# Rescheduling the convolution tail: windows sized per band, window loads split between two DMA queues, the first planes moved to the vector engine, and later gating

A Trainium2 kernel in raw Bass, reviewed for correctness before it was run.

## The reference

~~~python
import numpy as np
import jax
import jax.numpy as jnp
def _softmax(x, axis=-1):
    return jax.nn.softmax(x, axis=axis)
def _gelu(x):
    return jax.nn.gelu(x, approximate=True)
def _silu(x):
    return jax.nn.silu(x)
def _sigmoid(x):
    return jax.nn.sigmoid(x)
def _layernorm(x, axis=-1, eps=1e-05):
    m = jnp.mean(x, axis=axis, keepdims=True)
    v = jnp.var(x, axis=axis, keepdims=True)
    return (x - m) / jnp.sqrt(v + eps)
def _scatter_add(tgt, idx, src, axis=0):
    return tgt.at[idx].add(src)
def _segment_sum(src, seg, n):
    return jax.ops.segment_sum(src, seg, n)
kernel_name = 'mk_conv_seq_d2_conv_nchw32_r4_3a845d'
def setup_inputs(seed: int=0):
    np.random.seed(seed)
    _w = jnp.asarray
    def _rec_inputs():
        import jax
        import jax.numpy as jnp
        _gk = jax.random.key(seed)
        x = 7.22e-05 + 1 * jax.random.normal(jax.random.fold_in(_gk, 1), (16, 32, 32, 32), jnp.float32)
        return x
    x = _rec_inputs()
    def _L0_conv_setup():
        import jax, jax.numpy as jnp
        import numpy as np
        B, C, H, W = (16, 32, 32, 32)
        K = 8
        HP, WP = (H // K, W // K)
        P = HP * WP
        key = jax.random.key(seed)
        k1, k2 = jax.random.split(key)
        x = jax.random.normal(k1, (B, C, H, W), dtype=jnp.float32)
        g_weight = jax.random.normal(k2, (C * P, C * P), dtype=jnp.float32) * (1.0 / np.sqrt(C * P))
        return {'x': x, 'g_weight': g_weight}
    _L0_conv_all = _L0_conv_setup()
    _L0_conv_in = {k: v for k, v in _L0_conv_all.items() if k in ('g_weight',)}
    del _L0_conv_all
    def _L1_conv_setup():
        import jax, jax.numpy as jnp
        import numpy as np
        from jax import lax
        SHIFTS = (1, 3)
        DN = ('NCHW', 'OIHW', 'NCHW')
        def _diff_kernels(C):
            w1 = np.array([[[-1, 0, 0], [0, 1, 0], [0, 0, 0]], [[0, -1, 0], [0, 1, 0], [0, 0, 0]], [[0, 0, -1], [0, 1, 0], [0, 0, 0]], [[0, 0, 0], [-1, 1, 0], [0, 0, 0]]], dtype=np.float32)
            w1 = w1.reshape(4, 1, 3, 3)
            w2 = w1[:, :, ::-1, ::-1].copy()
            k1 = jnp.asarray(np.tile(w1, (C, 1, 1, 1)))
            k2 = jnp.asarray(np.tile(w2, (C, 1, 1, 1)))
            return (k1, k2)
        def _dwconv(x, w, dilation, groups):
            return lax.conv_general_dilated(x, w, window_strides=(1, 1), padding='SAME', rhs_dilation=(dilation, dilation), feature_group_count=groups, dimension_numbers=DN)
        def _spatial_attention(cen):
            B, C, H, W = cen.shape
            k1, k2 = _diff_kernels(C)
            outs = []
            for shift in SHIFTS:
                o1 = _dwconv(cen, k1, shift, C)
                o2 = _dwconv(cen, k2, shift, C)
                prod = (o1 * o2).reshape(B, C, 4, H, W)
                outs.append(jnp.min(prod, axis=2))
            out = jnp.stack(outs, axis=-1)
            return jnp.max(out, axis=-1) + jnp.mean(out, axis=-1)
        key = jax.random.key(seed)
        k1, k2, k3 = jax.random.split(key, 3)
        B, C, H, W = (8, 32, 64, 64)
        cen = jax.random.normal(k1, (B, C, H, W), dtype=jnp.float32)
        mask = jnp.ones((B, 1, H, W), dtype=jnp.float32)
        dw_weight = jax.random.normal(k2, (C, 1, 3, 3), dtype=jnp.float32) * 0.1
        pw_weight = jax.random.normal(k3, (C, C, 1, 1), dtype=jnp.float32) * 0.1
        return {'cen': cen, 'mask': mask, 'dw_weight': dw_weight, 'pw_weight': pw_weight}
    _L1_conv_all = _L1_conv_setup()
    _L1_conv_in = {k: v for k, v in _L1_conv_all.items() if k in ('mask', 'dw_weight', 'pw_weight')}
    del _L1_conv_all
    return {'x': x, 'L0_conv_g_weight': _L0_conv_in['g_weight'], 'L1_conv_mask': _L1_conv_in['mask'], 'L1_conv_dw_weight': _L1_conv_in['dw_weight'], 'L1_conv_pw_weight': _L1_conv_in['pw_weight']}
def reference(x, L0_conv_g_weight, L1_conv_mask, L1_conv_dw_weight, L1_conv_pw_weight):
    import jax
    import jax.numpy as jnp
    def _L0_conv_ref(x, g_weight):
        import jax, jax.numpy as jnp
        import numpy as np
        B, C, H, W = (16, 32, 32, 32)
        K = 8
        HP, WP = (H // K, W // K)
        P = HP * WP
        n, c, Hh, Ww = x.shape
        k = K
        hp, wp = (Hh // k, Ww // k)
        p = hp * wp
        residual = x
        xp = x.reshape(n, c, hp, k, wp, k).transpose(0, 1, 2, 4, 3, 5)
        xf = xp.reshape(n, c * p, k, k)
        out = jnp.einsum('oi,nikj->nokj', g_weight, xf)
        out = out.reshape(n, c, hp, wp, k, k).transpose(0, 1, 2, 4, 3, 5).reshape(n, c, Hh, Ww)
        return out + residual
    def _L1_conv_ref(cen, mask, dw_weight, pw_weight):
        import jax, jax.numpy as jnp
        import numpy as np
        from jax import lax
        SHIFTS = (1, 3)
        DN = ('NCHW', 'OIHW', 'NCHW')
        def _diff_kernels(C):
            w1 = np.array([[[-1, 0, 0], [0, 1, 0], [0, 0, 0]], [[0, -1, 0], [0, 1, 0], [0, 0, 0]], [[0, 0, -1], [0, 1, 0], [0, 0, 0]], [[0, 0, 0], [-1, 1, 0], [0, 0, 0]]], dtype=np.float32)
            w1 = w1.reshape(4, 1, 3, 3)
            w2 = w1[:, :, ::-1, ::-1].copy()
            k1 = jnp.asarray(np.tile(w1, (C, 1, 1, 1)))
            k2 = jnp.asarray(np.tile(w2, (C, 1, 1, 1)))
            return (k1, k2)
        def _dwconv(x, w, dilation, groups):
            return lax.conv_general_dilated(x, w, window_strides=(1, 1), padding='SAME', rhs_dilation=(dilation, dilation), feature_group_count=groups, dimension_numbers=DN)
        def _spatial_attention(cen):
            B, C, H, W = cen.shape
            k1, k2 = _diff_kernels(C)
            outs = []
            for shift in SHIFTS:
                o1 = _dwconv(cen, k1, shift, C)
                o2 = _dwconv(cen, k2, shift, C)
                prod = (o1 * o2).reshape(B, C, 4, H, W)
                outs.append(jnp.min(prod, axis=2))
            out = jnp.stack(outs, axis=-1)
            return jnp.max(out, axis=-1) + jnp.mean(out, axis=-1)
        C = cen.shape[1]
        out = lax.stop_gradient(_spatial_attention(cen))
        g = _dwconv(out, dw_weight, 1, C)
        g = lax.conv_general_dilated(g, pw_weight, (1, 1), 'SAME', dimension_numbers=DN)
        out_mask = jax.nn.sigmoid(g)
        return cen * out_mask + cen
    def _gn(v, G=16, eps=1e-05):
        B_, C_, H_, W_ = v.shape
        g = v.reshape(B_, G, C_ // G, H_, W_)
        m = jnp.mean(g, axis=(2, 3, 4), keepdims=True)
        s = jnp.var(g, axis=(2, 3, 4), keepdims=True)
        return ((g - m) / jnp.sqrt(s + eps)).reshape(v.shape)
    def _ln_c(v, eps=1e-06):
        m = jnp.mean(v, axis=1, keepdims=True)
        s = jnp.var(v, axis=1, keepdims=True)
        return (v - m) / jnp.sqrt(s + eps)
    def _ln_t(v, eps=1e-05):
        m = jnp.mean(v, axis=-1, keepdims=True)
        s = jnp.var(v, axis=-1, keepdims=True)
        return (v - m) / jnp.sqrt(s + eps)
    def _to_tokens(v):
        B_, C_, H_, W_ = v.shape
        return v.reshape(B_, C_, H_ * W_).transpose(0, 2, 1)
    def _from_tokens(t, like):
        B_, C_, H_, W_ = like.shape
        return t.transpose(0, 2, 1).reshape(B_, C_, H_, W_)
    x = _L0_conv_ref(x, L0_conv_g_weight)
    x = _L1_conv_ref(x, L1_conv_mask, L1_conv_dw_weight, L1_conv_pw_weight)
    return x
_drawn_inputs = setup_inputs
def setup_inputs(seed=0):
    import zlib
    import numpy as np
    out = dict(_drawn_inputs(seed))
    spreads = {}
    factors = {}
    for name, (base, spread) in spreads.items():
        noise = np.random.default_rng([zlib.crc32(name.encode()), seed]).standard_normal(out[name].shape)
        drawn = base * np.exp(spread * noise) if base else spread * noise
        out[name] = jnp.asarray(drawn.astype(out[name].dtype))
    for name, factor in factors.items():
        out[name] = (out[name] * factor).astype(out[name].dtype)
    return out
~~~

## The kernel before

This version passed the check below.

~~~python
import concourse.bass as bass
from concourse import mybir
from contextlib import ExitStack
def build(nc, x, g_weight, dw_weight, pw_weight, out):
    f32 = mybir.dt.float32
    ALU = mybir.AluOpType
    ACT = mybir.ActivationFunctionType
    N, C, H, W = x.shape
    QUADS = 4
    P = QUADS * C
    G = N // QUADS
    K = 8
    HP, WP = H // K, W // K
    BANK = 512
    PAD = 3
    CW = W + 2 * PAD
    AW = W + 2
    TAPS = 3
    SHIFTS = (1, 3)
    DIRS = ((1, 1), (1, 0), (1, -1), (0, 1))
    ND = len(DIRS)
    PLANES = [(s * dy, s * dx) for s in SHIFTS for dy, dx in DIRS]
    NP = len(PLANES)
    SLOT = (0, 1, 2, 0, 1, 1, 0, 2)
    SLOTS = 3
    T = HP + 1
    S_ROWS = [(max(0, K * t - PAD), min(H, K * (t + 1) - PAD)) for t in range(T)]
    V_ROWS = [(max(0, K * t - PAD - 1), min(H, K * (t + 1) - PAD - 1)) for t in range(T)]
    V_ROWS[T - 1] = (V_ROWS[T - 1][0], H)
    gw_v = g_weight.rearrange("(o w) i -> o (w i)", w=WP)
    x_v = x.rearrange("n c (h k) x -> (c h) n (k x)", h=HP)
    dw_v = dw_weight.rearrange("c one i j -> c i (one j)")
    pw_v = pw_weight.rearrange("o c a b -> o (c a b)")
    out_v = out.rearrange("(g q) c y x -> (q c) g (y x)", q=QUADS)
    with ExitStack() as ctx:
        def sb(name, shape):
            return ctx.enter_context(nc.sbuf_tensor(name, shape, f32))
        def sem(name):
            return ctx.enter_context(nc.semaphore(name))
        early = sb("early", [P, N * K * W + 2 * WP * C * HP * WP])
        x_sb = early[:, 0:N * K * W].rearrange("p (n f) -> p n f", n=N)
        w_at = N * K * W
        w_sb = early[:, w_at:w_at + WP * C * HP * WP].rearrange("p (m i k) -> p m k i", m=WP, k=WP)
        wt_at = w_at + WP * C * HP * WP
        wT = early[:, wt_at:wt_at + WP * WP * P].rearrange("p (k m o) -> p k m o", k=WP, m=WP)
        wT_h = early[:, wt_at:wt_at + WP * WP * P].rearrange("p (k m c h) -> p k m h c", k=WP, m=WP, h=HP)
        window = early[0:TAPS * C, 0:QUADS * G * K * AW].rearrange("p (q g f) -> p q g f", q=QUADS, g=G)
        stage = [early[:, wt_at + i * G * K * W:wt_at + (i + 1) * G * K * W] for i in range(2)]
        cen = sb("cen", [P, G, H + 2 * PAD, CW])
        att = sb("att", [P, G, H + 2, AW])
        u = [sb(f"u{j}", [P, G, (H if dy else K) + dy, W + abs(dx)]) for j, (dy, dx) in enumerate(PLANES)]
        m1 = sb("m1", [P, G * K * W])
        m3 = sb("m3", [P, G * K * W])
        eye = sb("eye", [P, (2 * WP - 1) * P])
        pw_sb = sb("pw_sb", [C, TAPS, C])
        dw_sb = sb("dw_sb", [TAPS * C, TAPS])
        wc = sb("wc", [TAPS * C, TAPS, C])
        slots = ctx.enter_context(nc.psum_tensor("slots", [P, SLOTS * 2 * BANK], f32))
        acc = ctx.enter_context(nc.psum_tensor("acc", [P, 2 * BANK], f32))
        w_loaded = sem("w_loaded")
        x_loaded = sem("x_loaded")
        taps_loaded = sem("taps_loaded")
        window_loaded = sem("window_loaded")
        stored = [sem("stored_0"), sem("stored_1")]
        eye_zeroed = sem("eye_zeroed")
        eye_ready = sem("eye_ready")
        cen_padded = sem("cen_padded")
        att_padded = sem("att_padded")
        w_turned = sem("w_turned")
        wT_ready = sem("wT_ready")
        pw_repeated = sem("pw_repeated")
        pw_turned = sem("pw_turned")
        wc_ready = sem("wc_ready")
        mixed = sem("mixed")
        cen_ready = sem("cen_ready")
        u_ready = sem("u_ready")
        u_copied = sem("u_copied")
        multiplied = sem("multiplied")
        compared = sem("compared")
        weighed = sem("weighed")
        att_ready = sem("att_ready")
        convolved = sem("convolved")
        sigmoid_ready = sem("sigmoid_ready")
        gate_ready = sem("gate_ready")
        gated = sem("gated")
        def rows(t):
            return S_ROWS[t][1] - S_ROWS[t][0]
        def u_new(j, t):
            dy = PLANES[j][0]
            r0, r1 = S_ROWS[t]
            return (r0 + (dy if t else 0), r1 + dy)
        def u_rows(j, r0, r1, col, t):
            base = 0 if PLANES[j][0] else S_ROWS[t][0]
            return u[j][:, :, r0 - base:r1 - base, col:col + W]
        def here(j, t):
            return u_rows(j, *S_ROWS[t], max(0, -PLANES[j][1]), t)
        def ahead(j, t):
            dy, dx = PLANES[j]
            r0, r1 = S_ROWS[t]
            return u_rows(j, r0 + dy, r1 + dy, max(0, dx), t)
        def packed(ap, n_rows):
            return ap[:, 0:G * n_rows * W].rearrange("p (g y x) -> p g y x", g=G, x=W)
        def slot(j, t):
            return slots[:, SLOT[j] * 2 * BANK:SLOT[j] * 2 * BANK + G * rows(t) * W]
        def slot_px(j, t):
            return slot(j, t).rearrange("p (g y x) -> p g y x", g=G, x=W)
        def n_compared(j, t):
            return NP * t - 2 * t + (ND - 1) * (j // ND) + j % ND
        def wait_slot(eng, j, t):
            before = [i for i in range(j) if SLOT[i] == SLOT[j]]
            if not before and t == 0:
                eng.wait_ge(wc_ready, 1)
                return
            i, t = (before[-1], t) if before else (max(i for i in range(NP) if SLOT[i] == SLOT[j]), t - 1)
            if i == NP - 1:
                eng.wait_ge(att_ready, t + 1)
            elif i % ND == 0:
                eng.wait_ge(multiplied, NP * t + i + 1)
            else:
                eng.wait_ge(compared, n_compared(i, t))
        block = ctx.enter_context(nc.Block())
        @block.sync
        def _(sp):
            sp.dma_start(early[:, w_at:wt_at], gw_v).then_inc(w_loaded, 16)
            sp.dma_start(x_sb, x_v).then_inc(x_loaded, 16)
            sp.dma_start(pw_sb[:, 0, :], pw_v).then_inc(taps_loaded, 16)
            for i in range(TAPS):
                sp.dma_start(dw_sb[C * i:C * (i + 1), :], dw_v[:, i, :]).then_inc(taps_loaded, 16)
            def store(t):
                r0, r1 = V_ROWS[t]
                sp.wait_ge(gated, t + 1)
                sp.dma_start(out_v[:, :, r0 * W:r1 * W],
                             stage[t % 2][:, 0:G * (r1 - r0) * W].rearrange("p (g f) -> p g f", g=G)
                             ).then_inc(stored[t % 2], 16)
            sp.wait_ge(att_padded, 1)
            sp.wait_ge(mixed, 2 * HP)
            for t in range(T):
                if t >= 1:
                    store(t - 1)
                    sp.wait_ge(convolved, t)
                sp.wait_ge(att_ready, t + 1)
                r0, r1 = V_ROWS[t]
                for i in range(TAPS):
                    for q in range(QUADS):
                        sp.dma_start(
                            window[C * i:C * (i + 1), q, :, 0:(r1 - r0) * AW],
                            att[C * q:C * (q + 1), :, r0 + i:r1 + i, :].rearrange("p g y x -> p g (y x)"),
                        ).then_inc(window_loaded, 16)
            store(T - 1)
            sp.wait_ge(stored[0], 16 * ((T + 1) // 2))
            sp.wait_ge(stored[1], 16 * (T // 2))
        @block.gpsimd
        def _(pool):
            nc.gpsimd.memset(eye[:], 0.0).then_inc(eye_zeroed, 1)
            pool.wait_ge(eye_zeroed, 1)
            mid = eye[:, (WP - 1) * P:WP * P]
            nc.gpsimd.affine_select(out=mid, in_=mid, compare_op=ALU.not_equal, fill=1.0, base=0,
                                    pattern=[[-1, P]], channel_multiplier=1).then_inc(eye_ready, 1)
            for edge in (att[:, :, 0, :], att[:, :, H + 1, :], att[:, :, 1:H + 1, 0], att[:, :, 1:H + 1, W + 1]):
                last = nc.gpsimd.memset(edge, 0.0)
            last.then_inc(att_padded, 1)
            pool.wait_ge(cen_padded, 1)
            for t in range(T):
                pool.wait_ge(cen_ready, min(2 * HP, 2 * (t + 1)))
                for j, (dy, dx) in enumerate(PLANES):
                    r0, r1 = u_new(j, t)
                    left = min(0, dx)
                    wide = W + abs(dx)
                    if dy == 0 and t >= 1:
                        pool.wait_ge(multiplied, NP * (t - 1) + j + 1)
                    base = 0 if dy else S_ROWS[t][0]
                    nc.gpsimd.tensor_tensor(
                        u[j][:, :, r0 - base:r1 - base, :],
                        cen[:, :, PAD + r0:PAD + r1, PAD + left:PAD + left + wide],
                        cen[:, :, PAD + r0 - dy:PAD + r1 - dy, PAD + left - dx:PAD + left - dx + wide],
                        ALU.subtract).then_inc(u_ready, 1)
        @block.scalar
        def _(act):
            def move_mixed(half):
                h = half // 2
                if half == 0:
                    act.wait_ge(cen_padded, 1)
                act.wait_ge(mixed, half + 1)
                for w in (2 * (half % 2), 2 * (half % 2) + 1):
                    last = nc.scalar.activation(
                        cen[:, :, PAD + K * h:PAD + K * (h + 1), PAD + K * w:PAD + K * (w + 1)],
                        acc[:, w * G * K * K:(w + 1) * G * K * K].rearrange("p (g y x) -> p g y x", g=G, x=K),
                        ACT.Copy)
                last.then_inc(cen_ready, 1)
            def copy_ahead(j, t):
                act.wait_ge(u_ready, NP * t + j + 1)
                wait_slot(act, j, t)
                nc.scalar.activation(slot_px(j, t), ahead(j, t), ACT.Copy).then_inc(u_copied, 1)
            def gate(t):
                n = G * (V_ROWS[t][1] - V_ROWS[t][0]) * W
                act.wait_ge(convolved, t + 1)
                nc.scalar.activation(acc[:, 0:n], acc[:, 0:n], ACT.Sigmoid).then_inc(sigmoid_ready, 1)
                act.wait_ge(sigmoid_ready, t + 1)
                nc.scalar.activation(acc[:, 0:n], acc[:, 0:n], ACT.Copy, bias=1.0).then_inc(gate_ready, 1)
            between = {0: {3: 2, 5: 3}, 1: {1: 4, 3: 5, 5: 6, 6: 7}}
            move_mixed(0)
            move_mixed(1)
            for t in range(T):
                for j in range(NP):
                    copy_ahead(j, t)
                    if j in between.get(t, {}):
                        move_mixed(between[t][j])
                if 1 <= t < T - 1:
                    gate(t - 1)
            gate(T - 2)
            gate(T - 1)
        @block.vector
        def _(dve):
            for edge in (cen[:, :, 0:PAD, :], cen[:, :, PAD + H:, :],
                         cen[:, :, PAD:PAD + H, 0:PAD], cen[:, :, PAD:PAD + H, PAD + W:]):
                last = nc.vector.memset(edge, 0.0)
            last.then_inc(cen_padded, 1)
            dve.wait_ge(eye_ready, 1)
            for k in range(WP):
                dve.wait_ge(w_turned, k + 1)
                nc.vector.tensor_tensor(
                    wT[:, k].rearrange("p m o -> p (m o)"), slots[:, k * BANK:(k + 1) * BANK],
                    eye[:, (WP - 1 - k) * P:(2 * WP - 1 - k) * P], ALU.add).then_inc(wT_ready, 1)
            dve.wait_ge(taps_loaded, 16 * (1 + TAPS))
            for i in range(1, TAPS):
                nc.vector.tensor_copy(pw_sb[:, i, :], pw_sb[:, 0, :]).then_inc(pw_repeated, 1)
            dve.wait_ge(pw_turned, 1)
            for i in range(TAPS):
                last = nc.vector.tensor_scalar(wc[:, i, :], slots[0:TAPS * C, 4 * BANK:4 * BANK + C],
                                               dw_sb[:, i:i + 1], -0.5, ALU.mult, ALU.mult)
            last.then_inc(wc_ready, 1)
            def multiply(j, t):
                dve.wait_ge(u_copied, NP * t + j + 1)
                if j % ND == 0:
                    m = (m1, m3)[j // ND]
                    nc.vector.tensor_tensor(packed(m, rows(t)), slot_px(j, t), here(j, t),
                                            ALU.mult).then_inc(multiplied, 1)
                else:
                    nc.vector.tensor_tensor(slot_px(j, t), slot_px(j, t), here(j, t),
                                            ALU.mult).then_inc(multiplied, 1)
            def compare(j, t, done):
                n = G * rows(t) * W
                m = (m1, m3)[j // ND]
                dve.wait_ge(multiplied, done)
                if j % ND > 1:
                    dve.wait_ge(compared, n_compared(j, t) - 1)
                dst = slot(j, t) if j == NP - 1 else m[:, 0:n]
                nc.vector.tensor_tensor(dst, slot(j, t), m[:, 0:n], ALU.max).then_inc(compared, 1)
            def finish(t):
                r0, r1 = V_ROWS[t]
                dve.wait_ge(gate_ready, t + 1)
                if t >= 2:
                    dve.wait_ge(stored[t % 2], 16 * (t // 2))
                nc.vector.tensor_tensor(packed(stage[t % 2], r1 - r0), packed(acc, r1 - r0),
                                        cen[:, :, PAD + r0:PAD + r1, PAD:PAD + W],
                                        ALU.mult).then_inc(gated, 1)
            for t in range(T):
                for what, j in (("m", 0), ("m", 1), ("m", 2), ("x", 1), ("m", 3), ("x", 2), ("m", 4), ("x", 3),
                                ("m", 5), ("m", 6), ("x", 5), ("m", 7), ("x", 6), ("x", 7)):
                    if what == "m":
                        multiply(j, t)
                    else:
                        compare(j, t, NP * t + j + 1)
                n = G * rows(t) * W
                dve.wait_ge(compared, n_compared(NP - 1, t))
                nc.vector.scalar_tensor_tensor(m3[:, 0:n], m1[:, 0:n], 3.0, slot(NP - 1, t), ALU.mult,
                                               ALU.add).then_inc(weighed, 1)
                nc.vector.scalar_tensor_tensor(slot(NP - 1, t), slot(NP - 1, t), 3.0, m1[:, 0:n], ALU.mult,
                                               ALU.add).then_inc(weighed, 1)
                if 1 <= t < T - 1:
                    finish(t - 1)
                r0, r1 = S_ROWS[t]
                dve.wait_ge(weighed, 2 * (t + 1))
                nc.vector.tensor_tensor(att[:, :, 1 + r0:1 + r1, 1:1 + W], slot_px(NP - 1, t),
                                        packed(m3, rows(t)), ALU.min).then_inc(att_ready, 1)
            finish(T - 2)
            finish(T - 1)
        @block.tensor
        def _(pe):
            pe.wait_ge(eye_ready, 1)
            pe.wait_ge(w_loaded, 16)
            ident = eye[:, (WP - 1) * P:WP * P]
            for k in range(WP):
                for m in range(WP):
                    at = (k * WP + m) * P
                    last = nc.tensor.transpose(slots[:, at:at + P], w_sb[:, m, k], ident)
                last.then_inc(w_turned, 1)
            pe.wait_ge(pw_repeated, TAPS - 1)
            nc.tensor.transpose(slots[0:TAPS * C, 4 * BANK:4 * BANK + C],
                                pw_sb[:].rearrange("p i c -> p (i c)"), ident[0:C, 0:C]).then_inc(pw_turned, 1)
            pe.wait_ge(wT_ready, WP)
            pe.wait_ge(x_loaded, 16)
            x_q = early[:, 0:N * K * W].rearrange("p (g q k w j) -> p q w g k j", g=G, q=QUADS, k=K, w=WP)
            for h in range(HP):
                for w in range(WP):
                    half = 2 * h + w // 2
                    if w % 2 == 0 and half >= 2:
                        pe.wait_ge(cen_ready, half - 1)
                    for k in range(WP):
                        for q in range(QUADS):
                            last = nc.tensor.matmul(
                                acc[C * q:C * (q + 1), w * G * K * K:(w + 1) * G * K * K],
                                wT_h[:, k, w, h], x_q[:, q, k],
                                start=k == 0, stop=k == WP - 1)
                    if w % 2:
                        last.then_inc(mixed, 1)
            pe.wait_ge(wc_ready, 1)
            pe.wait_ge(cen_ready, 2 * HP)
            for t in range(T):
                n_rows = V_ROWS[t][1] - V_ROWS[t][0]
                n_img = BANK // (n_rows * W)
                if t >= 1:
                    pe.wait_ge(gated, t)
                pe.wait_ge(window_loaded, 16 * TAPS * QUADS * (t + 1))
                for b in range(G // n_img):
                    for i in range(TAPS):
                        for q in range(QUADS):
                            src = window[:, q, b * n_img:(b + 1) * n_img, 0:n_rows * AW].rearrange(
                                "p g (y x) -> p g y x", x=AW)[:, :, :, i:i + W]
                            last = nc.tensor.matmul(acc[C * q:C * (q + 1), b * BANK:(b + 1) * BANK],
                                                    wc[:, i, :], src, start=i == 0, stop=i == TAPS - 1)
                last.then_inc(convolved, 1)
_INS = ['x', 'L0_conv_g_weight', 'L1_conv_dw_weight', 'L1_conv_pw_weight']
_OUTS = [((16, 32, 32, 32), 'float32')]
def kernel(**inputs):
    import numpy as _np
    import concourse.bacc as _bacc
    from concourse import mybir as _mybir
    from concourse.bass_utils import run_bass_kernel_spmd as _run
    nc = _bacc.Bacc("TRN2", target_bir_lowering=False, num_devices=1)
    arrays, args = {}, []
    for name in _INS:
        a = _np.ascontiguousarray(inputs[name])
        arrays[f"in_{name}_dram"] = a
        args.append(nc.dram_tensor(f"in_{name}_dram", a.shape, _mybir.dt.from_np(a.dtype), kind="ExternalInput").ap())
    for i, (shape, dtype) in enumerate(_OUTS):
        dt = _mybir.dt.from_np(_np.dtype(dtype))
        args.append(nc.dram_tensor(f"out_{i}_dram", shape, dt, kind="ExternalOutput").ap())
    build(nc, *args)
    r = _run(nc, [arrays], core_ids=[0])
    return r.results[0]["out_0_dram"]
~~~

## The change

The change shortens the critical path of the second convolution. The first two difference planes of band 0 are computed on the vector engine so that the pipeline starts sooner. The sigmoid gate and the final multiply for a band run two bands later, so neither engine stalls on the convolution. Window loads go ahead of the stores. For the last two bands they are shared between the sync and gpsimd queues, and the last band gets its own window space so that its load need not wait for the previous convolution.

~~~diff
--- before.py
+++ after.py
@@ -23,8 +23,10 @@
     NP = len(PLANES)
     SLOT = (0, 1, 2, 0, 1, 1, 0, 2)
     SLOTS = 3
     T = HP + 1
+    POOL_FROM = T - 2
+    DVE_PLANES = 2
     S_ROWS = [(max(0, K * t - PAD), min(H, K * (t + 1) - PAD)) for t in range(T)]
     V_ROWS = [(max(0, K * t - PAD - 1), min(H, K * (t + 1) - PAD - 1)) for t in range(T)]
     V_ROWS[T - 1] = (V_ROWS[T - 1][0], H)
     gw_v = g_weight.rearrange("(o w) i -> o (w i)", w=WP)
@@ -36,17 +38,21 @@
         def sb(name, shape):
             return ctx.enter_context(nc.sbuf_tensor(name, shape, f32))
         def sem(name):
             return ctx.enter_context(nc.semaphore(name))
-        early = sb("early", [P, N * K * W + 2 * WP * C * HP * WP])
+        in_window = [QUADS * G * (v1 - v0) * AW for v0, v1 in V_ROWS]
+        window_at = [0] * (T - 1) + [max(in_window)]
+        stage_at = max(window_at[-1] + in_window[-1], N * K * W + WP * C * HP * WP)
+        early = sb("early", [P, stage_at + 2 * G * K * W])
         x_sb = early[:, 0:N * K * W].rearrange("p (n f) -> p n f", n=N)
         w_at = N * K * W
         w_sb = early[:, w_at:w_at + WP * C * HP * WP].rearrange("p (m i k) -> p m k i", m=WP, k=WP)
         wt_at = w_at + WP * C * HP * WP
         wT = early[:, wt_at:wt_at + WP * WP * P].rearrange("p (k m o) -> p k m o", k=WP, m=WP)
         wT_h = early[:, wt_at:wt_at + WP * WP * P].rearrange("p (k m c h) -> p k m h c", k=WP, m=WP, h=HP)
-        window = early[0:TAPS * C, 0:QUADS * G * K * AW].rearrange("p (q g f) -> p q g f", q=QUADS, g=G)
-        stage = [early[:, wt_at + i * G * K * W:wt_at + (i + 1) * G * K * W] for i in range(2)]
+        window = [early[0:TAPS * C, at:at + n].rearrange("p (q g f) -> p q g f", q=QUADS, g=G)
+                  for at, n in zip(window_at, in_window)]
+        stage = [early[:, stage_at + i * G * K * W:stage_at + (i + 1) * G * K * W] for i in range(2)]
         cen = sb("cen", [P, G, H + 2 * PAD, CW])
         att = sb("att", [P, G, H + 2, AW])
         u = [sb(f"u{j}", [P, G, (H if dy else K) + dy, W + abs(dx)]) for j, (dy, dx) in enumerate(PLANES)]
         m1 = sb("m1", [P, G * K * W])
@@ -60,8 +66,9 @@
         w_loaded = sem("w_loaded")
         x_loaded = sem("x_loaded")
         taps_loaded = sem("taps_loaded")
         window_loaded = sem("window_loaded")
+        window_loaded_pool = sem("window_loaded_pool")
         stored = [sem("stored_0"), sem("stored_1")]
         eye_zeroed = sem("eye_zeroed")
         eye_ready = sem("eye_ready")
         cen_padded = sem("cen_padded")
@@ -73,8 +80,9 @@
         wc_ready = sem("wc_ready")
         mixed = sem("mixed")
         cen_ready = sem("cen_ready")
         u_ready = sem("u_ready")
+        u_ready_dve = sem("u_ready_dve")
         u_copied = sem("u_copied")
         multiplied = sem("multiplied")
         compared = sem("compared")
         weighed = sem("weighed")
@@ -91,8 +99,17 @@
             return (r0 + (dy if t else 0), r1 + dy)
         def u_rows(j, r0, r1, col, t):
             base = 0 if PLANES[j][0] else S_ROWS[t][0]
             return u[j][:, :, r0 - base:r1 - base, col:col + W]
+        def subtract(eng, j, t):
+            dy, dx = PLANES[j]
+            r0, r1 = u_new(j, t)
+            left, wide = PAD + min(0, dx), W + abs(dx)
+            base = 0 if dy else S_ROWS[t][0]
+            return eng.tensor_tensor(
+                u[j][:, :, r0 - base:r1 - base, :],
+                cen[:, :, PAD + r0:PAD + r1, left:left + wide],
+                cen[:, :, PAD + r0 - dy:PAD + r1 - dy, left - dx:left - dx + wide], ALU.subtract)
         def here(j, t):
             return u_rows(j, *S_ROWS[t], max(0, -PLANES[j][1]), t)
         def ahead(j, t):
             dy, dx = PLANES[j]
@@ -117,8 +134,16 @@
             elif i % ND == 0:
                 eng.wait_ge(multiplied, NP * t + i + 1)
             else:
                 eng.wait_ge(compared, n_compared(i, t))
+        def shift(eng, t, quads, loaded):
+            r0, r1 = V_ROWS[t]
+            for q in quads:
+                for i in range(TAPS):
+                    eng.dma_start(
+                        window[t][C * i:C * (i + 1), q],
+                        att[C * q:C * (q + 1), :, r0 + i:r1 + i, :].rearrange("p g y x -> p g (y x)"),
+                    ).then_inc(loaded, 16)
         block = ctx.enter_context(nc.Block())
         @block.sync
         def _(sp):
             sp.dma_start(early[:, w_at:wt_at], gw_v).then_inc(w_loaded, 16)
@@ -134,19 +159,14 @@
                              ).then_inc(stored[t % 2], 16)
             sp.wait_ge(att_padded, 1)
             sp.wait_ge(mixed, 2 * HP)
             for t in range(T):
+                if 1 <= t < T - 1:
+                    sp.wait_ge(convolved, t)
+                sp.wait_ge(att_ready, t + 1)
+                shift(sp, t, range(QUADS if t < POOL_FROM else QUADS // 2), window_loaded)
                 if t >= 1:
                     store(t - 1)
-                    sp.wait_ge(convolved, t)
-                sp.wait_ge(att_ready, t + 1)
-                r0, r1 = V_ROWS[t]
-                for i in range(TAPS):
-                    for q in range(QUADS):
-                        sp.dma_start(
-                            window[C * i:C * (i + 1), q, :, 0:(r1 - r0) * AW],
-                            att[C * q:C * (q + 1), :, r0 + i:r1 + i, :].rearrange("p g y x -> p g (y x)"),
-                        ).then_inc(window_loaded, 16)
             store(T - 1)
             sp.wait_ge(stored[0], 16 * ((T + 1) // 2))
             sp.wait_ge(stored[1], 16 * (T // 2))
         @block.gpsimd
@@ -161,20 +181,16 @@
             last.then_inc(att_padded, 1)
             pool.wait_ge(cen_padded, 1)
             for t in range(T):
                 pool.wait_ge(cen_ready, min(2 * HP, 2 * (t + 1)))
-                for j, (dy, dx) in enumerate(PLANES):
-                    r0, r1 = u_new(j, t)
-                    left = min(0, dx)
-                    wide = W + abs(dx)
-                    if dy == 0 and t >= 1:
+                for j in range(DVE_PLANES if t == 0 else 0, NP):
+                    if PLANES[j][0] == 0 and t >= 1:
                         pool.wait_ge(multiplied, NP * (t - 1) + j + 1)
-                    base = 0 if dy else S_ROWS[t][0]
-                    nc.gpsimd.tensor_tensor(
-                        u[j][:, :, r0 - base:r1 - base, :],
-                        cen[:, :, PAD + r0:PAD + r1, PAD + left:PAD + left + wide],
-                        cen[:, :, PAD + r0 - dy:PAD + r1 - dy, PAD + left - dx:PAD + left - dx + wide],
-                        ALU.subtract).then_inc(u_ready, 1)
+                    subtract(nc.gpsimd, j, t).then_inc(u_ready, 1)
+            for t in range(POOL_FROM, T):
+                pool.wait_ge(att_ready, t + 1)
+                pool.wait_ge(convolved, min(t, T - 2))
+                shift(pool, t, range(QUADS // 2, QUADS), window_loaded_pool)
         @block.scalar
         def _(act):
             def move_mixed(half):
                 h = half // 2
@@ -187,27 +203,30 @@
                         acc[:, w * G * K * K:(w + 1) * G * K * K].rearrange("p (g y x) -> p g y x", g=G, x=K),
                         ACT.Copy)
                 last.then_inc(cen_ready, 1)
             def copy_ahead(j, t):
-                act.wait_ge(u_ready, NP * t + j + 1)
+                if t == 0 and j < DVE_PLANES:
+                    act.wait_ge(u_ready_dve, j + 1)
+                else:
+                    act.wait_ge(u_ready, NP * t + j + 1 - DVE_PLANES)
                 wait_slot(act, j, t)
                 nc.scalar.activation(slot_px(j, t), ahead(j, t), ACT.Copy).then_inc(u_copied, 1)
             def gate(t):
                 n = G * (V_ROWS[t][1] - V_ROWS[t][0]) * W
                 act.wait_ge(convolved, t + 1)
                 nc.scalar.activation(acc[:, 0:n], acc[:, 0:n], ACT.Sigmoid).then_inc(sigmoid_ready, 1)
                 act.wait_ge(sigmoid_ready, t + 1)
                 nc.scalar.activation(acc[:, 0:n], acc[:, 0:n], ACT.Copy, bias=1.0).then_inc(gate_ready, 1)
-            between = {0: {3: 2, 5: 3}, 1: {1: 4, 3: 5, 5: 6, 6: 7}}
+            between = {(0, 1): 2, (0, 3): 3, (0, 6): 4, (0, 7): 5, (1, 1): 6, (1, 4): 7}
             move_mixed(0)
             move_mixed(1)
             for t in range(T):
                 for j in range(NP):
                     copy_ahead(j, t)
-                    if j in between.get(t, {}):
-                        move_mixed(between[t][j])
-                if 1 <= t < T - 1:
-                    gate(t - 1)
+                    if (t, j) in between:
+                        move_mixed(between[t, j])
+                    if j == ND - 1 and t >= 2:
+                        gate(t - 2)
             gate(T - 2)
             gate(T - 1)
         @block.vector
         def _(dve):
@@ -253,23 +272,26 @@
                     dve.wait_ge(stored[t % 2], 16 * (t // 2))
                 nc.vector.tensor_tensor(packed(stage[t % 2], r1 - r0), packed(acc, r1 - r0),
                                         cen[:, :, PAD + r0:PAD + r1, PAD:PAD + W],
                                         ALU.mult).then_inc(gated, 1)
+            dve.wait_ge(cen_ready, 2)
+            for j in range(DVE_PLANES):
+                subtract(nc.vector, j, 0).then_inc(u_ready_dve, 1)
             for t in range(T):
                 for what, j in (("m", 0), ("m", 1), ("m", 2), ("x", 1), ("m", 3), ("x", 2), ("m", 4), ("x", 3),
                                 ("m", 5), ("m", 6), ("x", 5), ("m", 7), ("x", 6), ("x", 7)):
                     if what == "m":
                         multiply(j, t)
                     else:
                         compare(j, t, NP * t + j + 1)
+                    if (what, j) == ("x", 2) and t >= 2:
+                        finish(t - 2)
                 n = G * rows(t) * W
                 dve.wait_ge(compared, n_compared(NP - 1, t))
                 nc.vector.scalar_tensor_tensor(m3[:, 0:n], m1[:, 0:n], 3.0, slot(NP - 1, t), ALU.mult,
                                                ALU.add).then_inc(weighed, 1)
                 nc.vector.scalar_tensor_tensor(slot(NP - 1, t), slot(NP - 1, t), 3.0, m1[:, 0:n], ALU.mult,
                                                ALU.add).then_inc(weighed, 1)
-                if 1 <= t < T - 1:
-                    finish(t - 1)
                 r0, r1 = S_ROWS[t]
                 dve.wait_ge(weighed, 2 * (t + 1))
                 nc.vector.tensor_tensor(att[:, :, 1 + r0:1 + r1, 1:1 + W], slot_px(NP - 1, t),
                                         packed(m3, rows(t)), ALU.min).then_inc(att_ready, 1)
@@ -310,13 +332,16 @@
                 n_rows = V_ROWS[t][1] - V_ROWS[t][0]
                 n_img = BANK // (n_rows * W)
                 if t >= 1:
                     pe.wait_ge(gated, t)
-                pe.wait_ge(window_loaded, 16 * TAPS * QUADS * (t + 1))
+                late = max(0, t + 1 - POOL_FROM)
+                pe.wait_ge(window_loaded, 16 * TAPS * (QUADS * (t + 1 - late) + QUADS // 2 * late))
+                if late:
+                    pe.wait_ge(window_loaded_pool, 16 * TAPS * (QUADS // 2) * late)
                 for b in range(G // n_img):
                     for i in range(TAPS):
                         for q in range(QUADS):
-                            src = window[:, q, b * n_img:(b + 1) * n_img, 0:n_rows * AW].rearrange(
+                            src = window[t][:, q, b * n_img:(b + 1) * n_img].rearrange(
                                 "p g (y x) -> p g y x", x=AW)[:, :, :, i:i + W]
                             last = nc.tensor.matmul(acc[C * q:C * (q + 1), b * BANK:(b + 1) * BANK],
                                                     wc[:, i, :], src, start=i == 0, stop=i == TAPS - 1)
                 last.then_inc(convolved, 1)
~~~

## The check

The check is the build for the chip, then a run in the instruction-level simulator with its race detector on. The run must end, and the outputs must be finite and agree with the reference within bounds. The ways it can end:

A. it passes
B. a data race: two accesses to the same memory (SBUF, PSUM or DRAM) that nothing orders, a PSUM bank conflict among them
C. a semaphore race: a wait that different increments can meet, or an increment or clear that is not ordered with a wait and can change what the wait sees
D. deadlock or hang: instructions wait on each other for ever, whether the build finds the cycle, the simulator stops, or the run times out
E. NaN or inf turns up in an output or on the way
F. wrong values: finite, but they differ from the reference by more than the check allows
G. a read of memory that was never written or still holds another tile's data, or an access out of bounds
H. the build refuses the kernel: no space, an operand or instruction that the hardware rules do not allow, or a check of the builder such as low-precision accumulation
I. the chip stops the program with an error

## The review, before the run

**Sizes.** `S_ROWS` has 5, 8, 8, 8, 3 rows and `V_ROWS` has 4, 8, 8, 8, 4. `in_window` is therefore 2176, 4352, 4352, 4352, 2176 floats.
- Windows 0 to 3 lie within 0..4352, window 4 at 4352..6528, and the stages at 6528..8576. They are disjoint where they need to be.
- All SBUF tensors sum to about 206,000 bytes per partition. This fits in 208 KiB.
- DMA shapes match: `[32, 4, rows*34]` on both sides.

**Reuse of `early`.**
- Windows cover `x_sb`, `w_sb` and the head of `wT`. SP waits `mixed >= 8`, and Pool waits `convolved >= 3`, which implies it.
- The stages cover `wT`, but `finish(0)` follows conv(0).
- Windows 1 to 3 are rewritten only after `convolved >= t`, on both queues. Safe.

**`att`.** Band t writes from row 8t-2, while the load of band t-1 reads through row 8t-3. These are disjoint although nothing orders them now. Pool's DMAs see the padded edges through `att_padded`, SP's loads, PE and `convolved`. Safe.

**DVE planes.**
- `cen_ready >= 2` covers band 0 and, through ACT's `cen_padded` wait, the padding.
- Dy=1 needs image rows up to 5, all within band 0.
- `multiply` reads `u` after `u_copied`, which follows `u_ready_dve`.
- `u_ready` starts at plane 2, and `NP * t + j + 1 - DVE_PLANES` matches. Safe.

**Deadlock.**
- The DVE reaches `finish(t-2)` after m0..m3, x1, x2. ACT reaches `gate(t-2)` after copy 3, which needs only m0.
- conv(t-2) needs att(t-2) and `finish(t-3)`, both earlier.
- SP's stores wait only on `finish` calls that do not depend on later loads.
- `between` delivers `cen_ready` 4, 6 and 8 before bands 1, 2 and 3 need them. No cycle.

**PSUM.** `acc` passes PE → ACT → DVE → PE through `convolved`, `gate_ready` and `gated`. `slots` uses other banks and its waits are unchanged. Safe.

**Stores.** `stored[t % 2]` never has two stores in flight around an intermediate wait, because `finish(t)` waits for the older one first.

**Window semaphores.** This place deserves the least trust. The totals add up:
- SP posts 36 DMAs (576) for bands 0 to 2, then 96 each for bands 3 and 4.
- PE waits for 576, 672 and 768.
- Pool posts 96 and 96, and PE waits for 96 and 192.

The totals do not say which DMA supplied an increment. Previously SP waited `convolved >= t` before every later load, so PE had passed its wait for band t-1 before more increments were issued. Now the guard is `if 1 <= t < T - 1`, which skips t=4. Pool uses `min(t, T - 2)`, which is 3 for both of its loads.

Before shift(4), SP waits only on `gated >= 3` (`finish(2)`, depending on conv(2)) and `att_ready >= 5`. The DVE's band 4 depends on `gate(2)`, not on conv(3). Nothing there requires shift(3) to have landed or PE to have passed its 672 wait.

Six band-3 DMAs and six band-4 DMAs can therefore be in flight on `window_loaded` while PE waits for `576 + 96`. Some band-4 completions can supply part of that 96 while a band-3 load is still writing. `window_loaded_pool` has the same flaw: 192 can be outstanding against a wait for 96.

Sharing a queue does not help. The Trainium skill's "DMA: Bandwidth & Descriptors" says completion is not FIFO per issuing engine and asks for one semaphore per in-flight slot. Separate window memory removes the overwrite but not the ambiguous count. Likely simulated timing still gives correct values, so the race detector should be what objects. The remedy is a separate semaphore for band 4 on each queue, or restoring `convolved >= 4`.

**Numerics.** The arithmetic is unchanged.

Chances: A 0.22, B 0.09, C 0.60, D 0.03, E 0.01, F 0.02, G 0.01, H 0.02, I 0.00.

Forecast: C.

## The result

The version failed with a semaphore race.

~~~text
SemaphoreRace: SP (I-116) increments semaphore 103:window_loaded from 672 to 688 and is not ordered after PE (I-952)'s wait for it >= 672, which can be met by SP (I-107) (incremented it to 592), SP (I-108) (incremented it to 608), SP (I-109) (incremented it to 624), SP (I-110) (incremented it to 640), SP (I-111) (incremented it to 656), SP (I-112) (incremented it to 672) and also by SP (I-108) (incremented it to 608), SP (I-109) (incremented it to 624), SP (I-110) (incremented it to 640), SP (I-111) (incremented it to 656), SP (I-112) (incremented it to 672) and this update: on hardware the wait may pass after either.
~~~

## The repair

A later version passed the same check. Against the failing version:

~~~diff
--- before.py
+++ after.py
@@ -66,8 +66,8 @@
         w_loaded = sem("w_loaded")
         x_loaded = sem("x_loaded")
         taps_loaded = sem("taps_loaded")
-        window_loaded = sem("window_loaded")
-        window_loaded_pool = sem("window_loaded_pool")
+        window_loaded = [sem("window_loaded"), sem("last_window_loaded")]
+        window_loaded_pool = [sem("window_loaded_pool"), sem("last_window_loaded_pool")]
         stored = [sem("stored_0"), sem("stored_1")]
         eye_zeroed = sem("eye_zeroed")
         eye_ready = sem("eye_ready")
@@ -135,14 +135,14 @@
                 eng.wait_ge(multiplied, NP * t + i + 1)
             else:
                 eng.wait_ge(compared, n_compared(i, t))
-        def shift(eng, t, quads, loaded):
+        def shift(eng, t, quads, sems):
             r0, r1 = V_ROWS[t]
             for q in quads:
                 for i in range(TAPS):
                     eng.dma_start(
                         window[t][C * i:C * (i + 1), q],
                         att[C * q:C * (q + 1), :, r0 + i:r1 + i, :].rearrange("p g y x -> p g (y x)"),
-                    ).then_inc(loaded, 16)
+                    ).then_inc(sems[t == T - 1], 16)
         block = ctx.enter_context(nc.Block())
         @block.sync
         def _(sp):
@@ -333,10 +333,13 @@
                 n_img = BANK // (n_rows * W)
                 if t >= 1:
                     pe.wait_ge(gated, t)
-                late = max(0, t + 1 - POOL_FROM)
-                pe.wait_ge(window_loaded, 16 * TAPS * (QUADS * (t + 1 - late) + QUADS // 2 * late))
-                if late:
-                    pe.wait_ge(window_loaded_pool, 16 * TAPS * (QUADS // 2) * late)
+                last_t = t == T - 1
+                first = T - 1 if last_t else 0
+                shared = max(0, t + 1 - max(first, POOL_FROM))
+                pe.wait_ge(window_loaded[last_t],
+                           16 * TAPS * (QUADS * (t + 1 - first - shared) + QUADS // 2 * shared))
+                if shared:
+                    pe.wait_ge(window_loaded_pool[last_t], 16 * TAPS * (QUADS // 2) * shared)
                 for b in range(G // n_img):
                     for i in range(TAPS):
                         for q in range(QUADS):
~~~

## Why

**Fault.** Two batches of window loads that can be in flight together count on one semaphore, and a wait for the first batch sits below the total of both.

**Counts on `window_loaded`.** `T` is 5 and `POOL_FROM` is 3.
- Each of bands 0 to 2 posts 12 DMAs of 16 from SP. That is 36 DMAs, or 576.
- Band 3 posts `QUADS // 2` = 2 quadrants × 3 taps = 6 DMAs, taking the value to 672.
- Band 4 posts 6 more, up to 768.

PE's wait before the band-3 convolution has `late` = 1, so it waits for 16·3·(4·3 + 2·1) = 672. This is the wait named as I-952. I-107 to I-112 raise the value to 592 through 672, so they are band 3's six loads. I-116 is the next increment, 672 to 688, the first load of band 4. The three numbers between fit `store(2)`'s wait and DMA and the wait on `att_ready`.

**Missing order.** The earlier version waited `sp.wait_ge(convolved, t)` before every load from band 1 on. For band 4 that meant `convolved >= 4`, so PE had passed its band-3 wait. The new guard `if 1 <= t < T - 1:` skips t = 4.

What remains before I-116 is `gated >= 3` and `att_ready >= 5`. `gated >= 3` comes from `finish(2)`, which rests on conv(2). `att_ready >= 5` comes from the DVE's band 4, whose trip includes `finish(2)` but not `finish(3)`. Nothing on that path needs conv(3), and SP never waits on `window_loaded`.

Band-4 increments can therefore arrive before PE's wait passes. The value 672 can be met by all of I-107 to I-112, or by increments that include I-116 while part of band 3 is outstanding. The message lists those two sets.

**Pool semaphore.** `window_loaded_pool` has the same shape. Both Pool loads wait `min(t, T - 2)` = 3, each posts 96, and PE waits for 96 at band 3. The message names only `window_loaded`. A run with only one of the two semaphores repaired is not shown (not run).

**Repair.** Three changes act together:
- Each of the two names becomes a pair of semaphores.
- `shift` picks one with `.then_inc(sems[t == T - 1], 16)`.
- PE waits on `window_loaded[last_t]` and `window_loaded_pool[last_t]`, with counts that restart at the last band.

At t = 3, `shared` = 1 and the waits are again 672 and 96, but those are now the full totals of the first pair. At t = 4, `first` = 4 and `shared` = 1, so both waits are 96 on the second pair. Each wait at bands 3 and 4 is then met only when every load it covers has landed. Bands 1 to 3 on SP still have the `convolved` wait between batches.

This cures the fault: the count means what PE takes it to mean, and band 4's early load is kept. No ordering was added. The rename of the `shift` parameter is incidental.

Restoring `convolved >= 4` before band 4's loads on both queues would also order the increments after the wait, but it gives up that overlap (not run).

**Unrelated.** The DVE planes with `u_ready_dve`, the `between` table, the later `gate` and `finish`, and the window and stage addresses are untouched by the repair.

**Not settled.** No values from the failing version are shown.

## On a chip

It could do harm: if band-4 completions make up part of 672 (or of 96 on the Pool semaphore) while a band-3 load is still landing, PE would multiply window data left from band 2, giving wrong numbers with no error. The Trainium skill's "DMA: Bandwidth & Descriptors" reports stale reads on trn2 from two in-flight DMAs sharing one semaphore. How likely it is here is not shown; band 4's loads are issued only after the whole of band 4's attention has been computed.

## The review in hindsight

The forecast was right and named the cause the tool then reported. The deciding step was going past the matching totals to ask which DMA supplies an increment: "The totals do not say which DMA supplied an increment."

It compared the old `convolved` wait, made before every load from band 1 on, with the new guard, which skips t = 4. It then followed `gated >= 3` and `att_ready >= 5` back to `finish(2)` and `gate(2)`, and found no path to conv(3). Its `576 + 96` is the 672 in the message.

It also kept two questions apart: the new memory for the last window removes the overwrite, while the shared count stays ambiguous. The first remedy it offered, a separate semaphore for band 4 on each queue, is the one the repair took. Its claim that `window_loaded_pool` has the same flaw follows from the code and agrees with the repair, though the message does not name that semaphore.

## What to carry to other kernels

When a load is moved ahead of a consumer's progress wait because it has its own buffer, check the semaphore as well as the buffer: the removed wait may also have kept the next batch's increments out of the previous batch's count. For each wait on a DMA semaphore, list every increment that can be issued before the wait passes and before all the loads it counts have landed; if they add up to more than the waited value, the wait does not tell which loads have landed. Give batches that can be in flight together separate semaphores, or order the later batch after the wait.
